# A change to a kernel

A Trainium2 kernel in raw Bass. Each change is traced through the code before it is run; then its result is given, and at the end why.

## The inputs

The reference program's inputs, by name, type and shape:

~~~text
x: float32 [3125, 256]
src: int32 [53125]
dst: int32 [53125]
L0_gnn_W1: float32 [256, 256]
L0_gnn_b1: float32 [256]
L0_gnn_W2: float32 [256, 256]
L0_gnn_b2: float32 [256]
L0_ffn_Wr: float32 [256, 8]
L0_ffn_br: float32 [8]
L0_ffn_ln_g: float32 [8, 256]
L0_ffn_ln_b: float32 [8, 256]
L0_ffn_W1: float32 [8, 256, 1024]
L0_ffn_b1: float32 [8, 1024]
L0_ffn_W2: float32 [8, 1024, 256]
L0_ffn_b2: float32 [8, 256]
L1_gnn_W: float32 [8, 256, 32]
L1_gnn_a: float32 [8, 160]
L1_ffn_gate_w: float32 [256, 16]
L1_ffn_gate_b: float32 [16]
L1_ffn_w1: float32 [16, 256, 512]
L1_ffn_b1: float32 [16, 512]
L1_ffn_w2: float32 [16, 512, 256]
L1_ffn_b2: float32 [16, 256]
L1_ffn_gamma: float32 [256]
L1_ffn_beta: float32 [256]
~~~

## The kernel

This version passes the check below. Parts that the changes do not touch are left out, as marked.

~~~python
import concourse.bass as bass
from concourse import mybir
from contextlib import ExitStack
F32 = mybir.dt.float32
BF16 = mybir.dt.bfloat16
FP16 = mybir.dt.float16
I32 = mybir.dt.int32
ALU = mybir.AluOpType
ACT = mybir.ActivationFunctionType
AX = mybir.AxisListType.X
P = 128
N, D, E = 3125, 256, 53125
KD = D // P
NT = -(-N // P)
TAIL = N - (NT - 1) * P
NR = NT * P
BINS = NT + 1
# ... lines 18 to 20 left out
SLOTS = 2 * HALF
# ... lines 22 to 24 left out
QP = -(-Q // 16) * 16
# ... lines 26 to 29 left out
HROW = D + HEADS
# ... lines 31 to 33 left out
DEPTH = 4
PIECE = 13
# ... lines 36 to 45 left out
class Names:
# ... lines 47 to 51 left out
    def __exit__(self, *error):
        if self.sems and error[0] is None:
# ... lines 54 to 65 left out
    def sem(self, name):
        self.sems.append(self.ctx.enter_context(self.nc.semaphore(f"{self.stage}_{name}")))
        return self.sems[-1]
# ... lines 69 to 75 left out
def tile_of(x, t):
    return x[:, bass.ds(t, 1), :].rearrange("p t d -> p (t d)")
# ... lines 78 to 81 left out
class Norm:
    GROUP = 5
    MINE = 3
    def __init__(self, m, tag):
        self.stats = m.sb(f"{tag}_stats", [P, NT, 6])
        self.mean = m.sb(f"{tag}_mean", [P, NT])
# ... lines 88 to 91 left out
        self.scale = m.sb(f"{tag}_scale", [P, NT])
# ... lines 93 to 95 left out
        self.scaled = m.sem(f"{tag}_scaled")
    def over_tiles(self, eng, first, last, step):
        with eng.Fori(0, NT // self.GROUP) as i:
            for j in range(first, last):
                op = step(self.GROUP * i + j)
        return op
    def count(self, nc, x, t):
        return nc.vector.bn_stats(self.stats[:, bass.ds(t, 1), :].rearrange("p t s -> p (t s)"), tile_of(x, t))
# ... lines 104 to 114 left out
    def scales(self, nc, ve):
        nc.vector.reciprocal(self.scale[:, :], self.root[:, :])
        ve.drain()
        nc.vector.scalar_tensor_tensor(self.shift[:, :], self.mean[:, :], -1.0, self.scale[:, :], ALU.mult, ALU.mult).then_inc(self.scaled, 1)
    def moments(self, nc, ve):
        self.variance(nc, ve)
        ve.wait_ge(self.rooted, 1)
        self.scales(nc, ve)
    def vector(self, nc, ve, x, z, done):
        self.over_tiles(ve, 0, self.GROUP, lambda t: self.count(nc, x, t))
        ve.drain()
        self.moments(nc, ve)
        self.over_tiles(ve, 0, self.MINE, lambda t: nc.vector.tensor_scalar(
            tile_of(z, t), tile_of(x, t), self.mean[:, bass.ds(t, 1)], self.scale[:, bass.ds(t, 1)], ALU.subtract, ALU.mult))
        ve.drain().then_inc(done, 1)
    def root_of_var(self, nc, act):
        act.wait_ge(self.var_ready, 1)
        nc.scalar.activation(self.root[:, :], self.var[:, :], ACT.Sqrt).then_inc(self.rooted, 1)
        act.wait_ge(self.scaled, 1)
        act.sem_inc(self.scaled, 1)
# ... lines 135 to 137 left out
    def scalar(self, nc, act, x, z, done):
        self.root_of_var(nc, act)
        self.over_tiles(act, self.MINE, self.GROUP, lambda t: self.write(nc, x, z, t))
        act.drain().then_inc(done, 1)
def constants(nc, c):
    with Names(nc, "const") as m:
        count = m.sb("count", [P, QP], I32)
# ... lines 145 to 147 left out
        with nc.Block() as block:
            @block.gpsimd
            def _(pool):
                nc.gpsimd.iota(count[:, :], pattern=[[1, QP]], base=0, channel_multiplier=0).then_inc(made, 1)
# ... lines 152 to 183 left out
def sort_edges(nc, c, e, o, a, x, w, low_d):
# ... lines 185 to 190 left out
    with Names(nc, "sort") as m:
        norm = Norm(m, "ln")
# ... lines 193 to 209 left out
        tiles = m.sb("tiles", [P, DEPTH, PIECE * BINS], FP16)
        high = m.sb("high", [P, DEPTH, BINS], FP16)
        rest = m.sb("rest", [P, DEPTH, PIECE * BINS], FP16)
# ... lines 213 to 236 left out
        filled, loaded, low_ready, low_out = m.sem("filled"), m.sem("loaded"), m.sem("low_ready"), m.sem("low_out")
# ... lines 238 to 245 left out
        squared, earlier_ready = m.sem("squared"), m.sem("earlier_ready")
        looked, picked = m.sem("looked"), m.sem("picked")
        end = m.sem("end")
        tick = m.sem("tick")
# ... lines 250 to 252 left out
        with nc.Block() as block:
            @block.sync
            def _(sp):
                sp.wait_ge(filled, 1)
                for rows_i, edges in ((src_rows, src), (dst_rows, dst)):
                    for g in range(3):
                        sp.dma_start(rows_i[:, g, :], edges[g * ROWG * P:(g + 1) * ROWG * P].rearrange("(c e) -> c e", e=P)).then_inc(loaded, 16)
                    sp.dma_start(rows_i[0:full // P, 3, :], edges[3 * ROWG * P:3 * ROWG * P + full // P * P].rearrange("(c e) -> c e", e=P)).then_inc(loaded, 16)
                    sp.dma_start(rows_i[full // P:full // P + 1, 3, 0:full % P], edges[E - full % P:E].rearrange("(c e) -> c e", c=1)).then_inc(loaded, 16)
# ... lines 262 to 286 left out
            def _(act):
                nc.scalar.activation(ident_h[:, :], c["ident"][:, :], ACT.Relu).then_inc(named, 1)
                act.wait_ge(cleared, 1)
                act.wait_ge(loaded, 160)
                load_nodes(act, x, a["x"], x_in)
                def make(n, s):
# ... lines 293 to 295 left out
                    nc.scalar.activation(tiles[:, s, :], in_tile[:, bass.ds(n * PIECE, PIECE), :].rearrange("p c t -> p (c t)"), ACT.Copy).then_inc(tiles_ready, 1)
# ... lines 297 to 304 left out
                    nc.scalar.activation(mine, mine, ACT.Relu, scale=-1.0, bias=c["ones"][:, 0:1]).then_inc(act_ready, 1)
                def keep(n, s):
                    act.wait_ge(counted, DEPTH + n + 1)
                    act.sem_inc(tick, 1)
                    nc.scalar.activation(local[:, bass.ds(n, 1), 1:, :].rearrange("p n c t -> p (n c t)"), ps[s][:, 0:PIECE * BINS], ACT.Copy).then_inc(kept, 1)
# ... lines 310 to 322 left out
                with act.Fori(0, NP // DEPTH) as i:
                    for s in range(DEPTH):
# ... lines 325 to 327 left out
                        nc.scalar.activation(tiles[:, s, :], in_tile[:, bass.ds(n * PIECE, PIECE), :].rearrange("p c t -> p (c t)"), ACT.Copy).then_inc(tiles_ready, 1)
                        for g, (lo, hi) in enumerate(GROUPS):
                            act.wait_ge(squared, NG * n + g + 1)
                            act.sem_inc(tick, 1)
                            nc.scalar.activation(earlier[:, s, lo * P:hi * P], sq[g][:, 0:(hi - lo) * P], ACT.Relu).then_inc(earlier_ready, 1)
                act.wait_ge(norm.var_ready, 1)
                nc.scalar.activation(norm.root[:, :], norm.var[:, :], ACT.Sqrt).then_inc(norm.rooted, 1)
            @block.tensor
            def _(pe):
# ... lines 337 to 357 left out
                def square(n, s):
                    pe.wait_ge(lane_ready, n + 1)
                    for g, (lo, hi) in enumerate(GROUPS):
# ... lines 361 to 367 left out
                        last.then_inc(squared, 1)
# ... lines 369 to 386 left out
                nc.tensor.matmul(ps_x[:, BINS:2 * BINS], c["before"][:, :], total[:, :], start=True, stop=True)
# ... lines 388 to 403 left out
            def _(ve):
# ... lines 405 to 408 left out
                nc.vector.tensor_scalar(later_h[:, :], c["before"][:, :], -1.0, None, ALU.add).then_inc(named, 1)
                ve.wait_ge(loaded, 160)
# ... lines 411 to 531 left out
                nc.vector.tensor_copy(e["tiles"][:, :], tile_i[:, 0:Q])
                ve.wait_ge(norm.rooted, 1)
# ... lines 534 to 546 left out
def place_edges(nc, c, e, o, w, x, y_d, slot_d):
    tile_f, dst_f, pos_q, pos_r, end_q, end_r = o["tile_f"], o["dst_f"], o["pos_q"], o["pos_r"], o["end_q"], o["end_r"]
    with Names(nc, "place") as m:
# ... lines 550 to 567 left out
        z_ready, turn_done, turn_kept, product, used, bias_ready, stored = (
            m.sem(n) for n in ("z_ready", "turn_done", "turn_kept", "product", "used", "bias_ready", "stored"))
        slots_ready, slots_turned, rows_kept, rows_out, end, tick = (
            m.sem(n) for n in ("slots_ready", "slots_turned", "rows_kept", "rows_out", "end", "tick"))
        groups = [(g, min(P, QP - g * P)) for g in range(-(-QP // P))]
        with nc.Block() as block:
            @block.sync
            def _(sp):
                with sp.Fori(0, NT) as t:
                    sp.wait_ge(used, t + 1)
                    sp.dma_start(y_d[bass.ds(t * P, P), :], tile_of(y, t)).then_inc(stored, 16)
# ... lines 579 to 581 left out
                sp.wait_ge(rows_out, 16 * len(groups))
                sp.wait_ge(stored, 16 * NT)
# ... lines 584 to 628 left out
            def _(act):
                def normalize(t, s):
                    nc.scalar.activation(z[:, s, :], tile_of(x, t), ACT.Identity,
                                         bias=w["ln"][:, 1, bass.ds(t, 1)], scale=w["ln"][:, 0, bass.ds(t, 1)]).then_inc(z_ready, 1)
                def keep(t, s):
                    act.wait_ge(turn_done, t + 1)
                    act.sem_inc(tick, 1)
                    nc.scalar.activation(turned[:, s, :], turn_ps[:, 0:D], ACT.Copy).then_inc(turn_kept, 1)
                def store(t, s):
                    act.wait_ge(product, t + 1)
                    act.sem_inc(tick, 1)
                    nc.scalar.activation(tile_of(x, t), out_ps[s][:, 0:D], ACT.Copy)
                    nc.scalar.activation(tile_of(y, t), out_ps[s][:, D:2 * D], ACT.Copy).then_inc(used, 1)
# ... lines 642 to 650 left out
                act.wait_ge(used, NT)
            @block.tensor
            def _(pe):
                def place(k, s):
# ... lines 655 to 657 left out
                def turn(t, s):
# ... lines 659 to 663 left out
                    last.then_inc(turn_done, 1)
                def project(t, s):
                    pe.wait_ge(turn_kept, t + 2)
                    pe.sem_inc(tick, 1)
                    nc.tensor.matmul(out_ps[s][:, 0:D], c["ident"][:, :], tile_of(x, t), start=True, stop=False)
# ... lines 669 to 683 left out
                with pe.Fori(0, NT // 2) as i:
                    for b in range(2):
                        t = 2 * i + b
                        for s in range(PLACES):
                            place(PLACES * t + s, s)
                            if s == 3:
                                turn(t, b)
                            if s == 9:
                                project(t, b)
                for t in range(NT // 2 * 2, EC // PLACES):
                    for s in range(PLACES):
                        place(PLACES * t + s, s)
                        if s == 3 and t < NT:
                            turn(t, 0)
                        if s == 9 and t < NT:
                            project(t, 0)
# ... lines 700 to 704 left out
                for g, n in groups:
                    last = nc.tensor.transpose(ps_x[0:n, g * P:(g + 1) * P], e["slot_src"][:, g * P:g * P + n], c["ident"][:, :])
                last.then_inc(slots_turned, 1)
class Project:
    def __init__(self, m, chunks, width, staged=None):
# ... lines 710 to 713 left out
        self.staged = m.sb("staged", [P, 2, chunks * P]) if staged is None else staged
        self.brought = m.sem("brought")
        self.turn_done, self.copied = m.sem("turn_done"), m.sem("copied")
        self.product, self.used = m.sem("product"), m.sem("used")
        self.tick = m.sem("project_tick")
    def over_tiles(self, eng, step, tiles=NT):
        with eng.Fori(0, tiles // 2) as i:
            for s in range(2):
                step(2 * i + s, s)
        for t in range(tiles // 2 * 2, tiles):
            step(t, t % 2)
    def tensor(self, nc, pe, ident, weight):
        pe.sem_inc(self.product, 2)
        pe.sem_inc(self.turn_done, 2)
        def turn(t, s):
            pe.wait_ge(self.brought, t + 1)
            pe.wait_ge(self.copied, t + 1)
            pe.sem_inc(self.tick, 1)
            for j in range(self.chunks):
                last = nc.tensor.transpose(self.turned_ps[s][:, j * P:(j + 1) * P], self.staged[:, s, j * P:(j + 1) * P], ident)
            last.then_inc(self.turn_done, 1)
        def multiply(t, s):
            pe.wait_ge(self.copied, 2 + t + 1)
            pe.wait_ge(self.used, t + 1)
            pe.sem_inc(self.tick, 1)
            for j in range(self.chunks):
                last = nc.tensor.matmul(self.out_ps[s][:, 0:self.width], self.turned[:, s, j * P:(j + 1) * P], weight(j),
                                        start=(j == 0), stop=(j == self.chunks - 1))
            last.then_inc(self.product, 1)
        def step(t, s):
            turn(t + 1, 1 - s)
            multiply(t, s)
# ... lines 746 to 772 stand in the diff
        bring(t, self.staged[:, s, 0:self.chunks * P]).then_inc(self.brought, 1)
    def pool(self, pool, bring):
        self.over_tiles(pool, lambda t, s: self.fetch(pool, bring, t, s))
    def vector(self, ve, bring, use):
        def fetch(t, s):
            self.fetch(ve, bring, t, s)
        ve.sem_inc(self.used, 2)
        def finish(t, s):
            ve.wait_ge(self.product, 2 + t + 1)
            ve.sem_inc(self.tick, 1)
            use(t, self.out_ps[s][:, 0:self.width]).then_inc(self.used, 1)
        def step(t, s):
            fetch(t + 2, s)
            finish(t, s)
        if bring is None:
            self.over_tiles(ve, finish)
            return
        for t in range(2):
            fetch(t, t)
        self.over_tiles(ve, step, NT - 2)
        for t in range(NT - 2, NT):
            finish(t, t % 2)
class Gather:
    def __init__(self, m, width, parts=(HALF,), rows=None):
        self.parts = parts
        self.rows = m.sb("rows", [P, SLOTS, width]) if rows is None else rows
# ... lines 799 to 803 left out
        self.tick = m.sem("gather_tick")
    def pool(self, nc, pool, e, table):
        turns = Q // SLOTS
        def bring(turn, b):
            nc.gpsimd.tensor_copy(self.index[:, b, :], e["slot_dst"][:, bass.ds(SLOTS * turn, SLOTS)]).then_inc(self.index_ready, 1)
        def gather(turn, b, last):
            starts = [h * HALF + sum(self.parts[:n]) for h in range(2) for n in range(len(self.parts))]
            for n, start in enumerate(starts):
                pool.wait_ge(self.freed, len(starts) * turn + n + 1)
                if n == 0:
                    pool.wait_ge(self.index_ready, turn + 1)
                pool.sem_inc(self.tick, 1)
                for s in range(start, start + self.parts[n % len(self.parts)]):
                    if s == SLOTS - 1 and not last:
                        bring(turn + 1, 1 - b)
                    pool.indirect_dma_start(out=self.rows[s] if isinstance(self.rows, list) else self.rows[:, s, :], out_offset=None, in_=table[:, :],
                                            in_offset=bass.IndirectOffsetOnAxis(ap=self.index[:, b, s:s + 1], axis=0)).then_inc(self.landed[s // 2], 16)
        bring(0, 0)
        with pool.Fori(0, turns // 2 - 1) as i:
            for b in range(2):
                gather(2 * i + b, b, False)
        for turn in range(turns - 2, turns):
            gather(turn, turn % 2, turn == turns - 1)
def tiles_of(nc, engine, e, part, count):
    return nc.values_load_multi_w_load_instructions(e["tiles"][0:1, bass.ds(part * count, count)], engines=[engine], min_val=0, max_val=NT - 1,
                                                    skip_runtime_bounds_check_because="tiles are held under NT when the table is made")[1]
def aggregate(nc, c, e, table, acc, bring, lent):
    banks = HALF // 2
    turns = Q // SLOTS
    with Names(nc, "sum0") as m:
# ... lines 834 to 837 left out
        apart, pick_ready, summed, added, tick = (m.sem(n) for n in ("apart", "pick_ready", "summed", "added", "tick"))
        with nc.Block() as block:
            @block.sync
            def _(sp):
                for n, part in enumerate(bring):
                    sp.wait_ge(summed, SLOTS * (n + 1))
                    part(sp)
# ... lines 845 to 848 left out
            def _(act):
                with act.Fori(0, turns) as i:
                    for h in range(2):
                        act.wait_ge(g.freed, 2 * i + h + 1)
                        act.sem_inc(tick, 1)
                        for s in range(HALF):
                            last = nc.scalar.activation(pick[h][:, s, :], c["count_f"][:, 0:P], ACT.Abs, scale=-1.0,
# ... lines 856 to 859 left out
                        nc.scalar.activation(pick[h], pick[h], ACT.Relu, scale=-1.0, bias=c["ones"][:, 0:1]).then_inc(pick_ready, 1)
# ... lines 861 to 897 left out
def aggregate_saved(nc, c, e, acc, odd, weight, saved_d):
# ... lines 899 to 902 left out
    with Names(nc, "sum1") as m:
        rows_in = m.sb("rows", [P, SLOTS, HROW])
        scaled = m.sb("scaled", [P, SLOTS, HROW])
# ... lines 906 to 908 left out
        apart, pick_ready, chosen, scaled_ready, summed, added, joined, weighed, tick = (
            m.sem(n) for n in ("apart", "pick_ready", "chosen", "scaled_ready", "summed", "added", "joined", "weighed", "tick"))
        count_ps = m.ps("count_ps")
        sums = (acc, odd)
        with nc.Block() as block:
# ... lines 914 to 927 left out
            def _(pool):
                def scale(i, p):
# ... lines 930 to 943 left out
            def _(act):
                def choose(i, f):
# ... lines 946 to 950 left out
                    nc.scalar.activation(scaled[:, f * FOUR:(f + 1) * FOUR, D:HROW],
                                         weight[:, bass.ds(n * FOUR * HEADS, FOUR * HEADS)].rearrange("p (s h) -> p s h", h=HEADS),
                                         ACT.Copy).then_inc(weighed, 1)
                    act.wait_ge(apart, n + 1)
                    act.sem_inc(tick, 1)
                    nc.scalar.activation(pick[:, f, 0:MINE, :], pick[:, f, 0:MINE, :], ACT.Relu, scale=-1.0, bias=c["ones"][:, 0:1]).then_inc(pick_ready, 1)
# ... lines 957 to 964 left out
            def _(pe):
                with pe.Fori(0, turns) as i:
                    for s in range(SLOTS):
                        f = s // FOUR
                        if s % FOUR == 0:
                            pe.wait_ge(pick_ready, 4 * i + f + 1)
                            pe.wait_ge(weighed, 4 * i + f + 1)
# ... lines 972 to 977 left out
                        nc.tensor.matmul(ps[s % banks][:, 0:HROW], pick[:, f, s % FOUR, :], scaled[:, s, :], start=True, stop=True).then_inc(summed, 1)
            @block.vector
            def _(ve):
# ... lines 981 to 1007 left out
                nc.vector.tensor_tensor(acc[:, :], acc[:, :], odd[:, :], ALU.add).then_inc(joined, 1)
                ve.wait_ge(joined, 1)
def route(nc, layer, c, e, a, x, acc, r, w, gate, gate_bias, z_d, again, bring):
# ... lines 1011 to 1014 left out
    with Names(nc, f"route{tag}") as m:
# ... lines 1016 to 1018 left out
        norm = Norm(m, "ln")
# ... lines 1020 to 1057 left out
        loaded, var_again, rooted_again, scales_ready = (m.sem(n) for n in ("loaded", "var_again", "rooted_again", "scales_ready"))
        turn_done, copied, product, weights_summed = (m.sem(n) for n in ("turn_done", "copied", "product", "weights_summed"))
# ... lines 1060 to 1064 left out
        groups = [slice(g, g + 5) for g in range(0, NT, 5)]
        spots = [(k, t) for k in range(TOP) for t in range(NT)]
        with nc.Block() as block:
            @block.sync
            def _(sp):
                sp.dma_start(gate_w[:, :, :], gate.rearrange("(k p) e -> p k e", p=P)).then_inc(loaded, 16)
                sp.dma_start(gate_b[:, :], gate_bias.partition_broadcast(P)).then_inc(loaded, 16)
# ... lines 1072 to 1074 left out
            def _(act):
                def keep(n):
                    act.wait_ge(table_ready, n + 1)
                    nc.scalar.dma_start(rows(z_d, groups[n].start, groups[n].stop), z[:, groups[n], :]).then_inc(kept, 16)
                nc.scalar.activation(again_root[:, 0:1], c["ones"][:, 0:1], ACT.Sqrt)
                for n, tiles in enumerate(PAIRED):
                    act.wait_ge(turn_done, n + 1)
                    if n >= 2:
                        act.wait_ge(product, n - 1)
                    nc.scalar.activation(turned[:, n % 2, 0:len(tiles) * D], turn_ps[n % 2][:, 0:len(tiles) * D], ACT.Copy).then_inc(copied, 1)
                    if n == ROOT_AFTER:
                        act.wait_ge(norm.var_ready, 1)
                        nc.scalar.activation(norm.root[:, :], norm.var[:, :], ACT.Sqrt).then_inc(norm.rooted, 1)
# ... lines 1088 to 1100 left out
                act.wait_ge(kept, 16 * len(groups))
                act.wait_ge(spots_known, 1)
                for k in range(TOP):
                    for n, tiles in enumerate(groups[:SHARE]):
# ... lines 1105 to 1108 left out
                        nc.scalar.activation(lane_hot[:, k, tiles, :], lane_hot[:, k, tiles, :], ACT.Relu, scale=-1.0, bias=c["ones"][:, 0:1]).then_inc(lanes_ready, 1)
            @block.tensor
            def _(pe):
                def turn(n):
# ... lines 1113 to 1116 left out
                    last.then_inc(turn_done, 1)
# ... lines 1118 to 1128 left out
                pe.wait_ge(loaded, 32)
# ... lines 1130 to 1142 left out
                for n, (k, t) in enumerate(spots):
# ... lines 1144 to 1146 left out
                    if t % 5 == 0:
                        if t // 5 < SHARE:
                            pe.wait_ge(lanes_ready, SHARE * k + t // 5 + 1)
                        else:
                            pe.wait_ge(lanes_behind, (len(groups) - SHARE) * k + t // 5 - SHARE + 1)
# ... lines 1152 to 1155 left out
            def _(ve):
# ... lines 1157 to 1174 left out
                ve.wait_ge(norm.rooted, 1)
                norm.scales(nc, ve)
                ve.drain()
                if again:
# ... lines 1179 to 1187 left out
                    nc.vector.tensor_tensor(z_shift[:, :], norm.shift[:, :], again_scale[:, :], ALU.mult).then_inc(scales_ready, 1)
# ... lines 1189 to 1223 left out
                nc.vector.tensor_tensor(first[:, :], best[:, 1, :], best[:, 0, :], ALU.subtract).then_inc(spread, 1)
# ... lines 1225 to 1265 left out
                ve.wait_ge(kept, 16 * len(groups))
# ... lines 1267 to 1312 left out
def experts(nc, layer, c, a, acc, r, w, z_d, ys_d):
    EX, NB, H, tag = layer["experts"], layer["blocks"], layer["hidden"], layer["name"]
    HC = H // P
    scaled = tag == "L0"
    func = ACT.Gelu if scaled else ACT.Relu
    w1_all, w2_sb, b1, b2 = w["first"], w["second"], a[f"{tag}_ffn_b1"], a[f"{tag}_ffn_b2"]
    with Names(nc, f"experts{tag}") as m:
# ... lines 1320 to 1338 left out
        turned, ready, hidden, acted, product, done, tick = (m.sem(n) for n in ("turned", "ready", "hidden", "acted", "product", "done", "tick"))
        loads = 16 * (1 + (2 if scaled else 0))
        with nc.Block() as block:
# ... lines 1342 to 1371 left out
            def _(pe):
                def turn(b, s, place, count):
                    pe.wait_ge(x_in[place], 16 * count)
# ... lines 1375 to 1403 left out
                def step(b, j, count):
                    turn(b + 1, (j + 1) % 2, (j + 1) % FEW, count)
                    hide(b, j % 2)
                    finish(b - 1, (j + 1) % 2)
# ... lines 1408 to 1437 left out
            def _(ve):
                def scale(b, s, lagging):
# ... lines 1440 to 1452 left out
                def shift(b, s, count):
                    ex = ve.value_load(r["owner"][0:1, bass.ds(b, 1)], min_val=0, max_val=EX - 1)
                    ve.wait_ge(product, 2 + b + 1)
                    if count is not None:
                        ve.wait_ge(y_out[s], 16 * count)
# ... lines 1458 to 1476 left out
def combine(nc, layer, r, ys_d, target, after):
    tag = layer["name"]
    with Names(nc, f"combine{tag}") as m:
        ys = m.sb("ys", [P, FEW, TOP, D])
        first, used, end, tick = m.sem("first"), m.sem("used"), m.sem("end"), m.sem("tick")
        landed = [m.sem(f"landed{s}") for s in range(FEW)]
        extra = after(m) if after else None
        with nc.Block() as block:
            @block.sync
            def _(sp):
                if extra:
                    extra.load(sp)
                def fetch(t, s, n):
                    sp.wait_ge(used, t + 1)
# ... lines 1491 to 1496 left out
                if extra:
                    extra.store(sp)
            @block.vector
            def _(ve):
                ve.sem_inc(used, FEW)
# ... lines 1502 to 1506 left out
                def some(t, places, n, turn):
                    tiles = [(t + j, s) for j, s in enumerate(places)]
# ... lines 1509 to 1512 left out
                    for mine, s in tiles:
                        ve.wait_ge(first, mine + 1)
                        ve.sem_inc(tick, 1)
                        add(1, mine, s, n, used)
                    if extra:
                        for mine, s in tiles:
                            ve.wait_ge(used, FEW + mine + 1)
# ... lines 1520 to 1529 left out
            if extra:
                extra.rest(block)
class Finish:
    GROUP = 5
    def __init__(self, nc, m, a, x, z, z_d, out):
        self.nc, self.a, self.x, self.z, self.z_d, self.out = nc, a, x, z, z_d, out
        self.affine = m.sb("affine", [P, 2, D])
        self.norm = Norm(m, "ln")
        self.affine_in, self.started = m.sem("affine_in"), m.sem("started")
        self.loaded, self.normed, self.total, self.stored = m.sem("loaded"), m.sem("normed"), m.sem("total"), m.sem("stored")
        self.groups = [slice(g, g + self.GROUP) for g in range(0, NT, self.GROUP)]
    def before(self, ve):
# ... lines 1542 to 1544 left out
        ve.wait_ge(self.loaded, 16)
        ve.sem_inc(self.started, 1)
    def each(self, t):
        self.norm.count(self.nc, self.z, t)
    def vector(self, ve):
        nc, x, z = self.nc, self.x, self.z
        self.norm.moments(nc, ve)
        for n, tiles in enumerate(self.groups):
            ve.wait_ge(self.normed, n + 1)
            nc.vector.tensor_tensor(z[:, tiles, :], z[:, tiles, :], self.affine[:, 0, :].unsqueeze(1).to_broadcast([P, self.GROUP, D]), ALU.mult)
            ve.drain()
            nc.vector.tensor_tensor(x[:, tiles, :], x[:, tiles, :], z[:, tiles, :], ALU.add).then_inc(self.total, 1)
    def rest(self, block):
        nc, z = self.nc, self.z
        @block.scalar
        def _(act):
            self.norm.root_of_var(nc, act)
            for tiles in self.groups:
                for t in range(tiles.start, tiles.stop):
                    last = self.norm.write(nc, z, z, t)
                last.then_inc(self.normed, 1)
    def load(self, sp):
        for j, name in enumerate(("L1_ffn_gamma", "L1_ffn_beta")):
            sp.dma_start(self.affine[:, j, :], self.a[name].partition_broadcast(P)).then_inc(self.affine_in, 16)
        sp.dma_start(self.z[:, :, :], rows(self.z_d, 0, NT)).then_inc(self.loaded, 16)
    def store(self, sp):
        for n, tiles in enumerate(self.groups):
            sp.wait_ge(self.total, n + 1)
            full = min(tiles.stop, NT - 1)
            sp.dma_start(rows(self.out, tiles.start, full), self.x[:, tiles.start:full, :]).then_inc(self.stored, 16)
        sp.dma_start(self.out[(NT - 1) * P:N, :], self.x[0:TAIL, NT - 1, :]).then_inc(self.stored, 16)
        sp.wait_ge(self.stored, 16 * (len(self.groups) + 1))
def heads(nc, c, a, x, acc, split, h_d, coef):
# ... lines 1578 to 1584 stand in the diff
        att = m.sb("att", [P, HEADS, 5, HD])
        ends = m.sb("ends", [P, 3, D])
        line = m.sb("line", [1, 2, KD, HEADS, HPART])
        row = m.sb("row", [P, NT, WIDTH])
        rest = m.sb("rest", [P, 2, G, D])
        work = m.sb("work", [P, 2, G, D])
        square = m.sb("square", [P, NT, HEADS])
        term = m.sb("term", [P, 3, NT, HEADS])
# ... lines 1593 to 1602 stand in the diff
            @block.sync
            def _(sp):
                sp.dma_start(w[:, :, 0:D], a["L1_gnn_W"].rearrange("(k p) o -> p k o", p=P)).then_inc(loaded, 16)
                sp.dma_start(att[:, :, :, :].rearrange("p h f d -> p (h f d)"), a["L1_gnn_a"].rearrange("h f -> (h f)").partition_broadcast(P)).then_inc(loaded, 16)
                for n, tiles in enumerate(groups):
                    sp.wait_ge(row_ready, n + 1)
                    sp.dma_start(rows(h_d, tiles.start, tiles.stop), row[:, tiles, 0:HROW]).then_inc(stored, 16)
# ... lines 1610 to 1628 stand in the diff
                flat = line[:, :, :, :, :].rearrange("p j f h d -> p (j f h d)")
                for j in range(2 * KD):
                    last = nc.tensor.transpose(coef_ps[:, j:j + 1], flat[:, j * P:(j + 1) * P], c["ident"][0:1, 0:1])
                last.then_inc(turned, 1)
                pe.wait_ge(w_ready, 1)
# ... lines 1634 to 1640 stand in the diff
                nc.vector.tensor_scalar(by_head(ends[:, 2, :]), att[:, :, 4, :], 0.5, None, ALU.mult)
                for j, scale in enumerate((1.0, -0.5)):
                    for f in range(KD):
                        last = nc.vector.tensor_scalar(line[:, j, f, :, :], att[0:1, :, 3 + j, f:HD:KD], scale, None, ALU.mult)
                last.then_inc(line_ready, 1)
                ve.drain()
                for j in range(2):
                    nc.vector.tensor_tensor(scaled[:, j, :, :], w[:, :, 0:D], ends[:, j, :].unsqueeze(1).to_broadcast([P, KD, D]), ALU.mult)
                ve.drain()
                for j in range(2):
                    last = nc.vector.tensor_reduce(w[:, :, D + j * HEADS:D + (j + 1) * HEADS], scaled[:, j, :, :].rearrange("p k (h d) -> p k h d", d=HD), AX, ALU.add)
                last.then_inc(w_ready, 1)
# ... lines 1653 to 1684 stand in the diff
                    nc.vector.tensor_copy(split[:, :, part, D:HROW], term[:, part, :, :])
                    ve.drain()
# ... lines 1687 to 1692 stand in the diff
    PARTS = 3
    WP = PARTS * HEADS
    with Names(nc, "scores") as m:
        g = Gather(m, HROW, parts=(EARLY, HALF - EARLY))
        lanes = m.sb("lanes", [P, 2, HALF * P], FP16)
        minus = m.sb("minus", [P, 2, HALF * P], BF16)
        node = m.sb("node", [P, PAIRS, 2, PARTS, HROW], BF16)
        size = m.sb("size", [P, HP, 2, KD, P])
        joint = m.sb("joint", [P, HP, 2, P])
        ends = m.sb("ends", [P, 2, HALF, HEADS])
        total = m.sb("total", [P, HALF, HEADS])
        centre = m.sb("centre", [P, 1])
        W = QP * HEADS
        NB = W // 512
        IN = 512 // P
        diff_ps = [m.ps(f"diff_ps{s}") for s in range(HP)]
        sum_ps = [m.ps(f"sum_ps{s}") for s in range(2)]
        lanes_in = [m.sem(f"lanes_in{s}") for s in range(2)]
        saved = [[m.sem(f"saved{s}{part}") for part in range(2)] for s in range(2)]
        minus_ready, staged, diffed, absed, sized, joined, reduced, kept, tick = (
            m.sem(n) for n in ("minus_ready", "staged", "diffed", "absed", "sized", "joined", "reduced", "kept", "tick"))
# ... lines 1714 to 1720 left out
        def chunk(row, f):
            return row[:, f:D:KD]
        with nc.Block() as block:
            @block.sync
            def _(sp):
                def spread(half, f):
                    sp.dma_start(lanes[:, f, :], slot_d[bass.ds(half * HALF, HALF), :].rearrange("c e -> (c e)").partition_broadcast(P)).then_inc(lanes_in[f], 16)
# ... lines 1728 to 1750 left out
            def _(pe):
                def differ(i, p):
# ... lines 1753 to 1755 left out
                    pe.wait_ge(staged, PAIRS * i + p + 1)
                    pe.wait_ge(joined, PAIRS * i + p + 1)
                    pe.sem_inc(tick, 1)
                    for j in range(2):
                        s = 2 * p + j
                        for f in range(KD):
                            out = diff_ps[p % HP][:, (KD * j + f) * P:(KD * j + f + 1) * P]
                            nc.tensor.matmul(out, chunk(g.rows[:, s, :], f), c["ident"][:, :], start=True, stop=False, is_transpose=True)
                            for part in range(PARTS):
                                last = nc.tensor.matmul(out, chunk(node[:, p, j, part, :], f), minus[:, s // HALF, s % HALF * P:(s % HALF + 1) * P],
                                                        start=False, stop=(part == PARTS - 1))
                    last.then_inc(diffed, 1)
                def reduce(i, p):
# ... lines 1769 to 1772 left out
                    for j in range(2):
                        s, half = 2 * p + j, p // HP
                        out = sum_ps[half][:, s % HALF * WP:(s % HALF + 1) * WP]
# ... lines 1776 to 1799 left out
            def _(act):
                act.wait_ge(centred, 1)
                for n in range(NB):
                    if n >= HP:
                        act.wait_ge(nodes_turned, n - HP + 1)
                    nc.scalar.activation(by_block(n).rearrange("p (b h g) -> p b h g", h=HEADS, g=GROUPS),
                                         nodes[:, n * IN:(n + 1) * IN, :].unsqueeze(2).to_broadcast([P, IN, HEADS, GROUPS]), ACT.Copy).then_inc(spread_out, 1)
# ... lines 1807 to 1812 left out
                def release(i, f, part):
                    first, last = (0, EARLY) if part == 0 else (EARLY, HALF)
                    act.wait_ge(kept, 2 * i + f + 1)
                    act.wait_ge(saved[f][part], 16 * (last - first) // 2 * (i + 1))
                    act.sem_inc(tick, 1)
                    nc.scalar.activation(ends[:, f, first:last, :], g.rows[:, f * HALF + first:f * HALF + last, D:HROW], ACT.Copy).then_inc(g.freed, 1)
# ... lines 1819 to 1840 left out
            def _(ve):
                def keep(half, f):
                    ve.wait_ge(reduced, PAIRS + half * HP + HP)
                    nc.vector.tensor_reduce(total[:, :, :], sum_ps[f][:, 0:HALF * WP].rearrange("p (s k h) -> p s h k", h=HEADS, k=PARTS), AX, ALU.add)
                    ve.drain()
                    ve.wait_ge(g.freed, 4 + 2 * half + 2)
# ... lines 1847 to 1853 left out
                def stage(i, p, tiles):
# ... lines 1855 to 1858 left out
                    last.then_inc(staged, 1)
# ... lines 1860 to 1867 left out
                def half(i, f, first=False, last=False):
# ... lines 1869 to 1907 left out
def edge_softmax(nc, c, e, score, weight, sums, node_t, change):
# ... lines 1909 to 1911 left out
    with Names(nc, "softmax") as m:
# ... lines 1913 to 1936 left out
        with nc.Block() as whole_block:
# ... lines 1938 to 1961 left out
            def _(act):
                for part in sums:
                    nc.scalar.activation(part[:, :], c["ones"][:, 0:1].to_broadcast([P, NT * HROW]), ACT.Copy, scale=0.0).then_inc(cleared, 1)
# ... lines 1965 to 1970 left out
            def _(ve):
# ... lines 1972 to 2011 left out
                def bound(n):
                    ve.wait_ge(returned, n + 1)
                    mine = rows[:, n * IN:(n + 1) * IN, :]
                    nc.vector.tensor_tensor(mine, mine, ps[n][:, :].rearrange("p (b r) -> p b r", b=IN), ALU.subtract).then_inc(bounded, 1)
# ... lines 2016 to 2022 left out
def weights_of(layer, a, w):
    EX, H, tag = layer["experts"], layer["hidden"], layer["name"]
    low = f"{tag}_ffn_W" if tag == "L0" else f"{tag}_ffn_w"
    def part(ex):
# ... lines 2027 to 2033 left out
def feed_forward(nc, layer, c, e, a, x, acc, dram, out, ahead=None):
# ... lines 2035 to 2056 left out
def build(nc, a, out):
    with Names.whole, Names(nc, "all") as keep:
# ... lines 2059 to 2078 left out
        with Names(nc, "sums0") as m:
            acc = m.sb("acc", [P, NT * D])
            feed_forward(nc, LAYERS[0], c, e, a, x, acc, dram, out,
                         lambda bring, lent: aggregate(nc, c, e, y_d, acc, bring, lent))
        with Names(nc, "sums1") as s:
            acc = s.sb("acc", [P, NT * HROW])
            with Names(nc, "gnn1") as m:
# ... lines 2086 to 2090 left out
                with Names(nc, "gnn1a") as k:
                    split = k.sb("split", [P, NT, 3, HROW], BF16)
# ... lines 2093 to 2121 left out
~~~

## The check

Each version is built for the chip and then run in the instruction-level simulator with its race detector on. The run must end, and the outputs must be finite and agree with the reference within bounds. A version can fail by a data race, a semaphore race, a deadlock, NaN or inf, wrong values, a read of memory that it has not written, or a refusal by the build. The simulator fills memory that was never written with NaN and refuses most reads of bytes that still belong to an earlier tile. The race detector takes semaphore waits and drains, with what follows from them, as order. Queue order serves between TensorE's matmuls and transposes, except in the row-tile case below; on another engine it does not order a compute instruction's write after an earlier compute instruction's read, whatever the distance. It also counts as data races, when nothing orders them, two engines on one PSUM bank and 32-partition quadrant, reads included; two matmuls from different row tiles of one tiling mode into one bank and quadrant; and two Pool instructions in which different Q7 cores both read or both write the same 16 partitions, the cores being counted from each operand's start partition. A wait on an engine's compute instruction covers its earlier compute instructions. Most reads of SBUF or PSUM bytes last written under another tensor's name are refused, padding included.

## Change 1, to the kernel above

~~~diff
--- before.py
+++ after.py
@@ -746,27 +746,17 @@
         turn(0, 0)
         self.over_tiles(pe, step, NT - 1)
         multiply(NT - 1, (NT - 1) % 2)
-    def scalar(self, nc, act, keep=None):
+    def scalar_steps(self, nc, act, keep):
         act.sem_inc(self.copied, 2)
+        act.sem_inc(self.used, 2)
         def copy(t, s):
             act.wait_ge(self.turn_done, 2 + t + 1)
             act.wait_ge(self.product, t + 1)
-            act.sem_inc(self.tick, 1)
             nc.scalar.activation(self.turned[:, s, :], self.turned_ps[s][:, 0:self.chunks * P], ACT.Copy).then_inc(self.copied, 1)
         def store(t, s):
             act.wait_ge(self.product, 2 + t + 1)
-            act.sem_inc(self.tick, 1)
             nc.scalar.activation(keep(t), self.out_ps[s][:, 0:self.width], ACT.Copy).then_inc(self.used, 1)
-        if keep is None:
-            self.over_tiles(act, copy)
-            return
-        act.sem_inc(self.used, 2)
-        def step(t, s):
-            copy(t + 1, 1 - s)
-            store(t, s)
-        copy(0, 0)
-        self.over_tiles(act, step, NT - 1)
-        store(NT - 1, (NT - 1) % 2)
+        return copy, store
     def fetch(self, eng, bring, t, s):
         eng.wait_ge(self.turn_done, t + 1)
         eng.sem_inc(self.tick, 1)
@@ -1578,7 +1568,6 @@
     G = 5
     WIDTH = HROW + HEADS
     with Names(nc, "heads") as m:
-        z = acc[:, 0:NT * D].rearrange("p (t d) -> p t d", d=D)
         norm = Norm(m, "ln")
         w = m.sb("w", [P, KD, WIDTH])
         scaled = m.sb("scaled", [P, 2, KD, D])
@@ -1593,10 +1582,9 @@
         coef_ps = m.ps("coef_ps")
         project = Project(m, KD, WIDTH)
         line_ready, turned = m.sem("line_ready"), m.sem("turned")
-        loaded, normed, tick, w_ready, rounded, left, row_ready, stored = (
-            m.sem(n) for n in ("loaded", "normed", "tick", "w_ready", "rounded", "left", "row_ready", "stored"))
+        loaded, tick, w_ready, rounded, left, squared, weighed, row_ready, stored = (
+            m.sem(n) for n in ("loaded", "tick", "w_ready", "rounded", "left", "squared", "weighed", "row_ready", "stored"))
         groups = [slice(g, g + G) for g in range(0, NT, G)]
-        ALONE = 3
         def by_head(ap):
             return ap.rearrange("p (h d) -> p h d", d=HD)
         with nc.Block() as block:
@@ -1610,19 +1598,40 @@
                 sp.wait_ge(stored, 16 * len(groups))
             @block.gpsimd
             def _(pool):
-                pool.wait_ge(normed, 2)
+                pool.wait_ge(norm.scaled, 1)
                 pool.sem_inc(tick, 1)
-                project.pool(pool, lambda t, place: nc.gpsimd.tensor_copy(place, tile_of(z, t)))
+                for t in range(NT):
+                    if t >= 2:
+                        pool.wait_ge(project.turn_done, 2 + t - 1)
+                    nc.gpsimd.tensor_scalar(project.staged[:, t % 2, :], x[:, t, :], norm.mean[:, t:t + 1], norm.scale[:, t:t + 1],
+                                            ALU.subtract, ALU.mult).then_inc(project.brought, 1)
             @block.scalar
             def _(act):
-                norm.scalar(nc, act, x, z, normed)
-                project.scalar(nc, act, lambda t: tile_of(row, t))
-                for n, tiles in enumerate(groups[ALONE:]):
-                    act.wait_ge(project.used, 2 + tiles.stop)
-                    nc.scalar.activation(split[:, tiles, 0, 0:D], row[:, tiles, 0:D], ACT.Copy).then_inc(rounded, 1)
-                    for part in range(2):
-                        act.wait_ge(left, 2 * n + part + 1)
-                        nc.scalar.activation(split[:, tiles, 1 + part, 0:D], rest[:, part, :, :], ACT.Copy).then_inc(rounded, 1)
+                norm.root_of_var(nc, act)
+                def square_of(n):
+                    act.wait_ge(project.used, 2 + groups[n].stop)
+                    act.wait_ge(weighed, n + 1)
+                    nc.scalar.activation(work[:, 0, :, :], row[:, groups[n], 0:D], ACT.Square).then_inc(squared, 1)
+                def round_off(n, part):
+                    act.wait_ge(left, 2 * n + part)
+                    nc.scalar.activation(split[:, groups[n], part, 0:D], rest[:, part - 1, :, :], ACT.Copy).then_inc(rounded, 1)
+                copy, store = project.scalar_steps(nc, act, lambda t: tile_of(row, t))
+                act.sem_inc(weighed, 1)
+                copy(0, 0)
+                for t in range(NT):
+                    if t + 1 < NT:
+                        copy(t + 1, (t + 1) % 2)
+                    store(t, t % 2)
+                    n, k = t // G - 1, t % G
+                    if n >= 0 and k == 0:
+                        square_of(n)
+                    if n >= 0 and k == 2:
+                        round_off(n, 1)
+                    if n >= 0 and k == 4:
+                        round_off(n, 2)
+                square_of(len(groups) - 1)
+                for part in (1, 2):
+                    round_off(len(groups) - 1, part)
             @block.tensor
             def _(pe):
                 pe.wait_ge(line_ready, 1)
@@ -1634,7 +1643,9 @@
                 project.tensor(nc, pe, c["ident"][:, :], lambda j: w[:, j, :])
             @block.vector
             def _(ve):
-                norm.vector(nc, ve, x, z, normed)
+                norm.over_tiles(ve, 0, norm.GROUP, lambda t: norm.count(nc, x, t))
+                ve.drain()
+                norm.moments(nc, ve)
                 ve.wait_ge(loaded, 32)
                 nc.vector.tensor_tensor(by_head(ends[:, 0, :]), att[:, :, 1, :], att[:, :, 2, :], ALU.add)
                 nc.vector.tensor_tensor(by_head(ends[:, 1, :]), att[:, :, 0, :], att[:, :, 2, :], ALU.subtract)
@@ -1653,32 +1664,22 @@
                 ve.wait_ge(turned, 1)
                 nc.vector.tensor_copy(coef[:, :, :].rearrange("p j f -> p (j f)"), coef_ps[:, 0:2 * KD])
                 half = ends[:, 2, :].unsqueeze(1).to_broadcast([P, G, D])
-                def rounded_part(n, tiles, part):
-                    if n >= ALONE:
-                        ve.wait_ge(rounded, 3 * (n - ALONE) + part + 1)
-                        return
-                    source = row[:, tiles, 0:D] if part == 0 else rest[:, part - 1, :, :]
-                    nc.vector.tensor_copy(split[:, tiles, part, 0:D], source)
-                    ve.drain()
                 for n, tiles in enumerate(groups):
                     mine = row[:, tiles, 0:D]
                     ve.wait_ge(project.used, 2 + tiles.stop)
-                    nc.vector.tensor_tensor(work[:, 0, :, :], mine, half, ALU.mult)
-                    rounded_part(n, tiles, 0)
-                    op = nc.vector.tensor_tensor(rest[:, 0, :, :], mine, split[:, tiles, 0, 0:D], ALU.subtract)
-                    if n >= ALONE:
-                        op.then_inc(left, 1)
-                    ve.drain()
-                    nc.vector.tensor_tensor(work[:, 1, :, :], work[:, 0, :, :], mine, ALU.mult)
-                    rounded_part(n, tiles, 1)
-                    op = nc.vector.tensor_tensor(rest[:, 1, :, :], rest[:, 0, :, :], split[:, tiles, 1, 0:D], ALU.subtract)
-                    if n >= ALONE:
-                        op.then_inc(left, 1)
-                    ve.drain()
+                    nc.vector.tensor_copy(split[:, tiles, 0, 0:D], mine)
+                    ve.drain()
+                    if n >= 1:
+                        ve.wait_ge(rounded, 2 * n - 1)
+                    nc.vector.tensor_tensor(rest[:, 0, :, :], mine, split[:, tiles, 0, 0:D], ALU.subtract).then_inc(left, 1)
+                    ve.wait_ge(squared, n + 1)
+                    nc.vector.tensor_tensor(work[:, 1, :, :], work[:, 0, :, :], half, ALU.mult).then_inc(weighed, 1)
+                    ve.drain()
+                    ve.wait_ge(rounded, 2 * n + 1)
+                    nc.vector.tensor_tensor(rest[:, 1, :, :], rest[:, 0, :, :], split[:, tiles, 1, 0:D], ALU.subtract).then_inc(left, 1)
                     nc.vector.tensor_reduce(square[:, tiles, :], work[:, 1, :, :].rearrange("p t (h d) -> p t h d", d=HD), AX, ALU.add)
                     ve.drain()
                     nc.vector.tensor_tensor(row[:, tiles, D:HROW], row[:, tiles, D:HROW], square[:, tiles, :], ALU.add).then_inc(row_ready, 1)
-                    rounded_part(n, tiles, 2)
                 nc.vector.scalar_tensor_tensor(term[:, 0, :, :], row[:, :, HROW:WIDTH], -1.0, square[:, :, :], ALU.mult, ALU.subtract)
                 ve.drain()
                 for part in range(3):
@@ -1687,6 +1688,7 @@
                     if part < 2:
                         nc.vector.tensor_tensor(term[:, part + 1, :, :], term[:, part, :, :], split[:, :, part, D:HROW], ALU.subtract)
                         ve.drain()
+                ve.wait_ge(rounded, 2 * len(groups))
 def scores(nc, c, e, split, h_d, saved_d, slot_d, coef, score, node_t, change):
     turns = Q // SLOTS
     HP = HALF // 2
~~~

### Trace

1. Hunks in diff order.
 - `Project.scalar` becomes `scalar_steps`: it seeds `copied` and `used` by 2, returns `copy` and `store`, and drops the ticks and the loops.
 - `heads` loses `z`, its view of `acc`.
 - Semaphores: `normed` goes, `squared` and `weighed` come, and `ALONE` goes.
 - Pool now writes `project.staged` straight from `x` with `tensor_scalar`, after waiting on `norm.scaled`.
 - Scalar runs an unrolled loop with `square_of` (writes `work[:,0]`) and `round_off` (writes `split` parts 1 and 2).
 - Vector stops writing z, and its group loop is rebuilt around `work`, `rest`, `split`, `left`, `squared`, `weighed` and `rounded`.
 - A closing `ve.wait_ge(rounded, 2 * len(groups))` is added.

2. Constants: N=3125 gives NT=25, so `groups` has 5 slices of 5 tiles. `staged` is `[P, 2, chunks*P]` = `[P, 2, 256]`, and `x[:, t, :]` is 256 wide. The shapes agree.

3. Does Pool read `mean` and `scale` after they are written? `scales` puts the `scaled` increment on the last `scalar_tensor_tensor`. The reciprocal that writes `scale` stands before it with a drain between, and `mean` has already been read by that point. A wait on the instruction covers the earlier ones. `pool.wait_ge(norm.scaled, 1)` closes it.

4. Can `scaled` race? Two engines increment it: Vector to 1, then Scalar by `act.sem_inc(self.scaled, 1)` to 2. Scalar's increment follows `act.wait_ge(self.scaled, 1)`, so value 1 can only come from Vector. Pool's wait at 1 is therefore never satisfied by Scalar's increment without Vector's having happened. Scalar's later increment is not ordered with Pool's wait, yet it cannot change what that wait proves. A mild doubt remains over how strictly the detector treats a second incrementing engine.

5. Pool reuse of `staged`. At t=2 the wait is `turn_done >= 3`: PE's seed of 2 plus turn 0. At t=24 it is `>= 25`, which is 2 plus turns 0 to 22, so turn 22, the previous reader of slot 0, is done. Each instruction increments `brought`, and `turn(t)` waits for t+1. The operands are all SBUF, the Q7 cores keep their own partitions, and the two pointer scalars come from the same kind of `Norm` tile. The Trainium skill bars GpSimd from PSUM. Closed.

6. Are any bytes of `z` still read? The printed new lines of `heads` do not read `acc`. The next visible touch is `edge_softmax`, whose Scalar writes `part` from `c["ones"]` for each of `sums`. No orphan read is visible.

7. `copy` and `store` by hand.
 - copy(0): `turn_done >= 3`, `product >= 1` (seed 2). copy(1): `turn_done >= 4`, `product >= 2`. store(0): `product >= 3`, which is multiply(0).
 - PE runs turn(0), turn(1), multiply(0). turn(1) needs `copied >= 2`, met by the seed; multiply(0) needs `copied >= 3` and `used >= 1`.
 - copy(12): `product >= 13` = 2 plus multiplies 0 to 10, so `turned[0]` is free. store(24): `product >= 27`, the total.
 - multiply(t) waits `used >= t+1`, that is store(t-2), before writing that bank again. turn(t) waits `copied >= t+1`, that is copy(t-2). PSUM readers and PE writers stay apart.
 - The ticks are gone, but both waits still stand on Scalar before the activation. `route` uses the same static form, two waits then an activation. The waits themselves carry the order, so nothing is lost.

8. Deadlock through the interleaving?
 - t=5: `square_of(0)` needs `used >= 7`; stores 0 to 5 give 8. `weighed >= 1` is the seed.
 - t=7: `round_off(0,1)` needs `left >= 1`. Vector gets there on `used >= 7` alone, with no `rounded` wait at n=0.
 - Vector then needs `squared >= 1`, issued at t=5, writes `work[:,1]`, increments `weighed` to 2, and waits `rounded >= 1` from t=7. That yields `left = 2`, for t=9.
 - t=10: `square_of(1)` needs `weighed >= 2`, already produced by group 0.
 - Middle group n=2: Vector needs `rounded >= 3` before `rest[:,0]` (t=12), then `squared >= 3` (t=15), then `rounded >= 5` (t=17).
 - End: t=24 does `round_off(3,2)` on `left >= 8`; then `square_of(4)` on `used >= 27` and `weighed >= 5` (seed plus four); then `left >= 9` and `>= 10`. Vector group 4 needs `rounded >= 7`, `squared >= 5` and `rounded >= 9`. The final `rounded >= 10` is met.
 No wait points to something behind itself. PE's earlier `w_ready` comes from Vector before its group loop, so that path also moves.

9. Is `weighed` seeded safely by Scalar while Vector increments it? Scalar's seed precedes its first wait. Vector's first increment follows `squared >= 1`, which follows that wait. Every threshold n+1 then needs all n Vector increments. The order is fully chained.

10. `work`. Scalar writes `work[:,0]` for n after `weighed >= n+1`, attached to Vector's read for n-1. Vector reads it after `squared >= n+1`. Vector's `work[:,1]` is followed by a drain before `tensor_reduce`, and the drain after the reduce precedes the next group's write. Closed both ways.

11. `rest` and `split`.
 - `rest[:,0]` for n overwrites bytes Scalar read in round_off(n-1,1): value 2n-1, exactly the wait. Vector's own earlier read, in the `rest[:,1]` subtraction, is covered by the drain after the reduce.
 - `rest[:,1]` for n overwrites bytes read by round_off(n-1,2), value 2n; the wait is 2n+1, which covers it.
 - Vector's read of `split` part 1 waits for the same 2n+1, its writer. Its read of `rest[:,0]` has the drain after `work[:,1]` in between. Part 0 is written by Vector and drained before use.
 - Scalar reads `rest[:,0]` on `left >= 2n+1` and `rest[:,1]` on `2n+2`, the matching increments.

12. `row`. Scalar's own stores are read by its Square after a `used` wait. Vector's addition touches only columns D to HROW, disjoint from columns 0 to D. The DMA waits for `row_ready`, which follows Vector's `used` wait, so both kinds of write are covered. `term` reads columns from HROW on and `square`, which is drained.

13. Values. The old product was (row·0.5·end)·row; the new one is row² times the same factor, differing only by rounding. The Trainium skill lists Square as an activation function and gives it a budget of 1 ULP. The three-part split is the same subtraction chain, with conversion now shared by both engines in every group. `x` minus mean times scale equals the former z.

14. Other callers of `project.scalar`: none is printed outside `heads`. The remaining code is left out and no verdict rests on it. No tile is added.

15. Weighing. No fault was found on a printed line. The riskiest new access is Vector overwriting `rest[:,0]` and `rest[:,1]` while Scalar may still be rounding them. It is closed by `ve.wait_ge(rounded, 2 * n - 1)` and `ve.wait_ge(rounded, 2 * n + 1)`. The remaining doubt is the doubly incremented `norm.scaled` under Pool's wait. The forecast is a pass.

Verdict before the run: it passes the check (chance of passing: 82 in 100).

### Result

The version passed the check. It also gave the right result on a Trainium2 chip.

## Why change 1 passed

A near version failed with a data race:

~~~text
RaceCondition: Single-core race (core 0)
READ(heads_row) without proper synchronization with prior op WRITE(heads_row) which is Activation instruction #1455, but this READ is only synchronized with Activation instructions through #1454.
Prior Instruction I-6975 : ACT Activation wait:S[heads_product]>=7 out=[dt.float32@heads_row_set+1088:[[6800, 128], [1, 272]]] in=[dt.float32@heads_out_ps0_set:[[512, 128], [1, 272]], 0, 1, 0] func=ActivationFunctionType.Copy  update:S[heads_used]++1
[cut]
~~~

From that version to this one:

~~~diff
--- before.py
+++ after.py
@@ -1601,10 +1601,14 @@
                 pool.wait_ge(norm.scaled, 1)
                 pool.sem_inc(tick, 1)
-                project.pool(pool, lambda t, place: nc.gpsimd.tensor_scalar(place, tile_of(x, t), norm.mean[:, bass.ds(t, 1)], norm.scale[:, bass.ds(t, 1)],
-                                                                            ALU.subtract, ALU.mult))
+                for t in range(NT):
+                    if t >= 2:
+                        pool.wait_ge(project.turn_done, 2 + t - 1)
+                    nc.gpsimd.tensor_scalar(project.staged[:, t % 2, :], x[:, t, :], norm.mean[:, t:t + 1], norm.scale[:, t:t + 1],
+                                            ALU.subtract, ALU.mult).then_inc(project.brought, 1)
             @block.scalar
             def _(act):
                 norm.root_of_var(nc, act)
                 def square_of(n):
+                    act.wait_ge(project.used, 2 + groups[n].stop)
                     act.wait_ge(weighed, n + 1)
                     nc.scalar.activation(work[:, 0, :, :], row[:, groups[n], 0:D], ACT.Square).then_inc(squared, 1)
@@ -1671,4 +1675,5 @@
                     ve.wait_ge(squared, n + 1)
                     nc.vector.tensor_tensor(work[:, 1, :, :], work[:, 0, :, :], half, ALU.mult).then_inc(weighed, 1)
+                    ve.drain()
                     ve.wait_ge(rounded, 2 * n + 1)
                     nc.vector.tensor_tensor(rest[:, 1, :, :], rest[:, 0, :, :], split[:, tiles, 1, 0:D], ALU.subtract).then_inc(left, 1)
~~~

The place that could most easily break is Scalar's Square in `square_of`. It reads `row[:, groups[n], 0:D]`, which `store` wrote earlier on the same queue. On ACT, queue order alone does not satisfy the race detector; it takes waits and drains, per the check.

In the near version `square_of` had only `act.wait_ge(weighed, n + 1)`. For n = 0 Scalar's own seed meets that.

The message names the unprotected write. `heads_row` offset 1088 is 4 × 272, and the wait is product >= 7 = 2 + 4 + 1, so it is store(4), ACT #1455. The reader's line is cut; likely it is the Square of group 0, issued at t = 5. Vector's reads of `row` already follow `project.used`.

"Through #1454" also fits. Between them, store(5) waits on `product >= 8`, so on multiply(5). That had waited on `copied >= 8`, copy(5), likely #1454, and on `used >= 6`, store(3). Nothing reached store(4).

This version adds `act.wait_ge(project.used, 2 + groups[n].stop)`. For group 0 that is used >= 7: the seed of 2 plus stores 0 to 4. For the last group it is 27, all 25 stores. Each store carries `.then_inc(self.used, 1)`, so the wait covers every tile the Square reads.

The trace in hindsight. Step 12 decided it: `row` stores "are read by its Square after a `used` wait", with the count in step 8 (`used >= 7`, stores 0 to 4 needed, 0 to 5 issued). Step 15 put the riskiest access at `rest` instead. The near version's message shows that the read of `row` was a place that did break; the `rest` waits close as step 11 counted them, and no version without them is shown.

The pass settles the doubt left in step 4 about the second increment of `norm.scaled` beside Pool's wait, as far as the check goes. The chip's right result is a separate run. By step 14, the forecast, which stands in step 15, rested on no left-out line.

To carry over. When a ScalarE loop is rearranged so that one activation reads what earlier activations on the same queue wrote, check for a wait whose count reaches the last such write; waits that pass through other engines may stop one instruction short.
